# A change to a kernel

A Trainium2 kernel in raw Bass. Each change is traced through the code before it is run; then its result is given, and at the end why.

## The inputs

From the reference program:

~~~python
kernel_name = 'mk_cond_seq_d4_seqx_r8_df0d8f'
~~~

The reference program's inputs, by name, type and shape:

~~~text
x: float32 [8, 128, 128]
cond_1024: float32 [8, 128]
mask_BxS_ik0: int32 [8, 128]
L0_cond_wq: float32 [128, 128]
L0_cond_wk: float32 [32, 128]
L0_cond_wv: float32 [32, 128]
L0_cond_wo: float32 [128, 128]
L0_cond_w1: float32 [512, 128]
L0_cond_b1: float32 [512]
L0_cond_w2: float32 [128, 512]
L0_cond_b2: float32 [128]
L0_cond_wc: float32 [768, 128]
L0_cond_bc: float32 [768]
L1_cond_norm_g: float32 [128]
L1_cond_norm_b: float32 [128]
L1_cond_Wq: float32 [128, 128]
L1_cond_bq: float32 [128]
L1_cond_Wk: float32 [128, 128]
L1_cond_bk: float32 [128]
L1_cond_Wv: float32 [128, 128]
L1_cond_bv: float32 [128]
L1_cond_emb_W: float32 [128, 256]
L1_cond_emb_b: float32 [256]
L1_cond_sn_g: float32 [128]
L1_cond_sn_b: float32 [128]
L1_cond_out_W: float32 [128, 128]
L1_cond_out_b: float32 [128]
L2_cond_ln1_w: float32 [128]
L2_cond_ln1_b: float32 [128]
L2_cond_ln2_w: float32 [128]
L2_cond_ln2_b: float32 [128]
L2_cond_wq: float32 [128, 128]
L2_cond_bq: float32 [128]
L2_cond_wk: float32 [128, 128]
L2_cond_bk: float32 [128]
L2_cond_wv: float32 [128, 128]
L2_cond_bv: float32 [128]
L2_cond_wo: float32 [128, 128]
L2_cond_bo: float32 [128]
L2_cond_wt_attn: float32 [128, 256]
L2_cond_bt_attn: float32 [256]
L2_cond_wt_ffn: float32 [128, 256]
L2_cond_bt_ffn: float32 [256]
L2_cond_w1: float32 [128, 512]
L2_cond_b1: float32 [512]
L2_cond_w2: float32 [512, 128]
L2_cond_b2: float32 [128]
L3_cond_norm_w: float32 [128]
L3_cond_scale_w: float32 [128, 128]
L3_cond_scale_b: float32 [128]
L3_cond_shift_w: float32 [128, 128]
L3_cond_shift_b: float32 [128]
L3_cond_qkv_w: float32 [384, 128]
L3_cond_proj_w: float32 [128, 128]
L3_cond_proj_b: float32 [128]
L3_cond_mlp_w1: float32 [1024, 128]
L3_cond_mlp_b1: float32 [1024]
L3_cond_mlp_w2: float32 [128, 512]
L3_cond_mlp_b2: float32 [128]
~~~

## The kernel

This version passes the check below. Parts that the changes do not touch are left out, as marked.

~~~python
from contextlib import ExitStack
import concourse.bass as bass
from concourse import mybir
F32 = mybir.dt.float32
BF16 = mybir.dt.bfloat16
I32 = mybir.dt.int32
ALU = mybir.AluOpType
ACT = mybir.ActivationFunctionType
AX = mybir.AxisListType
B, T, D = 8, 128, 128
H, HD = 16, 8
GH = 4
NG = H // GH
U = 4
S = B // U
N = S * T
F = 512
FC = F // D
NATT = 3
NGROUPS = NATT * B * NG
NSEQ = NATT * B
MASKED = -1e30
WEIGHTS = [
    ("cond0", 6 * D), ("q0", D), ("k0", D), ("v0", D), ("o0", D), ("up0", F), ("down0", F),
    ("cond1", 2 * D), ("q1", D), ("k1", D), ("v1", D), ("o1", D),
# ... lines 26 to 28 left out
LOADS = [("cond0",), ("q0", "k0", "v0"), ("o0", "up0", "down0"), ("cond1", "q1", "k1", "v1", "o1"),
         ("cond2a", "cond2m", "q2", "k2", "v2", "o2"), ("up2", "down2"), ("cond3", "q3", "k3", "v3", "o3"),
         ("up3", "down3")]
VECTORS = [
# ... lines 33 to 35 left out
    ("bcond2a", 2), ("bcond2m", 2), ("bup2", FC), ("bdown2", 1),
    ("g3", 1), ("bcond3", 2), ("bo3", 1), ("bup3", 2 * FC), ("bdown3", 1),
]
CONST = 2 * D + GH + NG + S
NORMS = ["0a", "0m", "1a", "1s", "2a", "2m", "3a", "3m"]
EPS = 1e-5
EPS3 = 1e-6
def columns(items):
    at, out = 0, {}
    for name, n in items:
        out[name] = slice(at, at + n)
        at += n
    return out, at
WCOL, WTOTAL = columns(WEIGHTS)
VCOL, VTOTAL = columns(VECTORS)
def norm_steps(which, bank0, bank1):
    return [("stats", which, (bank0,)), ("normed", which, ()), ("turned", which, (bank1,))]
def plan():
    out = []
    def spread(u, first, step, steps):
        out.extend((first + i * step, u, *s) for i, s in enumerate(steps))
    for u in range(U):
        m = (u % 3,)
        first, step = [(-12, 1), (-11, 1), (-2, 1.5), (5, 1.5)][u]
# ... lines 60 to 79 left out
    for i, (_, u, kind, which, banks) in enumerate(out):
        if kind == "stats" and banks:
            upto = next(k for k, s in enumerate(out) if s[1:4] == (u, "normed", which))
            assert not any(set(s[4]) & set(banks) for s in out[i + 1:upto]), (u, which)
    return out
def build(nc, x_in, c_in, w_in, rows_in, mask_in, const_in, out):
    with ExitStack() as ctx:
        def sb(name, shape, dt=F32):
            return ctx.enter_context(nc.sbuf_tensor(name, shape, dt))
        def sem(name):
            return ctx.enter_context(nc.semaphore(name))
        def sems(name, n):
            return [sem(f"{name}{i}") for i in range(n)]
        w = sb("w", [128, WTOTAL])
        vec = sb("vec", [128, VTOTAL])
        rows = sb("rows", [128, 2, 1, D])
        mask_i = sb("mask_i", [128, B, T], I32)
        masked = sb("masked", [128, B, 1, T], BF16)
        first_row = sb("first_row", [128, T], BF16)
        const = sb("const", [128, CONST])
        ident = const[:, 0:D]
        blocks = const[:, D:2 * D]
        of_head = const[:, 2 * D:2 * D + GH]
        of_strip = const[:, 2 * D + GH:2 * D + GH + NG]
        minus_half = const[:, 2 * D + GH + NG:CONST]
        x_tok = sb("x_tok", [128, B, D])
        y_tok = sb("y_tok", [128, B, D])
        def per_unit(name, shape, n=U):
            tiles = [sb(f"{name}{i}", shape) for i in range(n)]
            return [tiles[u % n] for u in range(U)]
        xT = per_unit("xT", [128, S, T])
        xhat = per_unit("xhat", [128, S, D])
        hT = per_unit("hT", [128, S, T])
        qT = per_unit("qT", [128, S, T])
        kT = per_unit("kT", [128, S, T])
        q_strip = per_unit("q_strip", [128, S, NG, T])
        k_head = per_unit("k_head", [128, S, GH, T])
        v_pad = per_unit("v_pad", [128, S, H, 32])
        att = per_unit("att", [128, S, T])
        scaled = per_unit("scaled", [128, S, T], 2)
# ... lines 120 to 150 left out
        bq2_scaled = sb("bq2_scaled", [128, 1])
        bo2_full = sb("bo2_full", [128, 1])
        bup3_half = sb("bup3_half", [128, FC])
        probs = sb("probs", [128, 4, GH, T])
        probsT = sb("probsT", [128, 2, H, T])
        neg_max = sb("neg_max", [128, NGROUPS, GH])
        den = sb("den", [128, NSEQ, H])
        rden = sb("rden", [128, NSEQ, H, 1])
        rden_wide = sb("rden_wide", [128, 2, H, HD])
        rdenT = sb("rdenT", [128, 2, T])
        psum = [ctx.enter_context(nc.psum_tensor(f"ps{i}", [128, 512], F32)) for i in range(8)]
        ps_scores, ps_turned, ps_att, ps_dense = psum[0:2], psum[2:4], psum[4], psum[5:8]
        x_loaded, vec_loaded, const_loaded, row_loaded = sem("x_loaded"), sem("vec_loaded"), sem("const_loaded"), sem("row_loaded")
        w_loaded = sems("w_loaded", len(LOADS))
        stored = sem("stored")
        c_tanh_ready, silu_ready = sem("c_tanh_ready"), sem("silu_ready")
        cond_ready = sem("cond_ready")
        filled = sems("filled", 3)
        drained = sems("drained", 3)
        x_ready = sems("x_ready", U)
        var_ready, rstd_ready, xhat_ready = sems("var_ready", U), sems("rstd_ready", U), sems("xhat_ready", U)
        qk_ready = sems("qk_ready", U)
        lin_sub, lin_exp = sems("lin_sub", U), sems("lin_exp", U)
        lin_tanh, lin_silu = sems("lin_tanh", U), sems("lin_silu", U)
        gate_halves = sem("gate_halves")
        y_ready = sem("y_ready")
        scores_ready, max_ready, probs_ready = sem("scores_ready"), sem("max_ready"), sem("probs_ready")
        turned_ready, turned_read = sem("turned_ready"), sem("turned_read")
        rden_ready, att_ready, rdenT_ready, att_read = sem("rden_ready"), sem("att_ready"), sem("rdenT_ready"), sem("att_read")
        dve_own = sem("dve_own")
        STEPS = plan()
        FIRST, LAST = int(STEPS[0][0]) - 1, int(STEPS[-1][0]) + 2
        step_of = {(s[1], s[2], s[3]): s for s in STEPS}
        before, fills, drains, last_of = {}, {}, {}, {}
        n_fill, n_drain = [0, 0, 0], [0, 0, 0]
        SUMS = [("enter", 0), ("out", 0), ("down", 0), ("lin_out", 1), ("out", 2), ("down", 2), ("out", 3), ("down", 3)]
        BEFORE_NORM = {"0m": 2, "1a": 3, "2a": 4, "2m": 5, "3a": 6, "3m": 7}
# ... lines 188 to 196 left out
        gated_no = {s: i for i, s in enumerate(x for x in STEPS if x[2] == "gated")}
        def slots():
            for t in range(FIRST, LAST):
                yield t, [s for s in STEPS if int(s[0] - FIRST) + FIRST == t]
        def wait_done(eng, step, b):
            _, u, kind, arg, _ = step
            if (kind, arg) in SUMS:
                eng.wait_ge(x_ready[u], SUMS.index((kind, arg)) + 1)
            elif kind == "leave":
                eng.wait_ge(y_ready, u + 1)
            else:
                eng.wait_ge(drained[b], drains[step, b])
        def wait_written(eng, u, kind, arg):
            step = step_of[u, kind, arg]
            for b in step[4]:
                wait_done(eng, step, b)
        def wait_free(eng, step, b):
            if before[step, b] is not None:
                wait_done(eng, before[step, b], b)
        def wait_filled(eng, step, b):
            eng.wait_ge(filled[b], fills[step, b])
        def wait_weights(eng, name):
            eng.wait_ge(w_loaded[next(i for i, names in enumerate(LOADS) if name in names)], 16)
        def vcol(name, i=0):
            at = VCOL[name].start + i
            return vec[:, at:at + 1]
        def wcol(name, i=0):
            at = WCOL[name].start + i * D
            return w[:, at:at + D]
        def att_no(layer):
            return (0, 2, 3).index(layer)
        def group(g):
            a, r = divmod(g, B * NG)
            u, r = divmod(r, S * NG)
            return (0, 2, 3)[a], u, r // NG, r % NG
        def by_seq(tile):
            return tile.rearrange("p (s t) -> p s t", s=S)
        NO = {n: i for i, n in enumerate(NORMS)}
        block = ctx.enter_context(nc.Block())
        @block.sync
        def _(sp):
            sp.dma_start(vec[:, :], c_in).then_inc(vec_loaded, 16)
            sp.dma_start(x_tok[:, :, :], x_in.rearrange("b t d -> t b d")).then_inc(x_loaded, 16)
            for i in range(1, len(LOADS), 2):
                cols = slice(WCOL[LOADS[i][0]].start, WCOL[LOADS[i][-1]].stop)
                sp.dma_start(w[:, cols], w_in[:, cols]).then_inc(w_loaded[i], 16)
            for u in range(U):
                sp.wait_ge(y_ready, u + 1)
                sp.dma_start(out.rearrange("b t d -> t b d")[:, u * S:(u + 1) * S, :],
                             y_tok[:, u * S:(u + 1) * S, :]).then_inc(stored, 16)
            sp.wait_ge(stored, 16 * U)
        @block.gpsimd
        def _(pool):
            pool.dma_start(rows[:, :, :, :].rearrange("p a o d -> p (a o d)"), rows_in.partition_broadcast(128)).then_inc(row_loaded, 16)
            pool.dma_start(mask_i[:, :, :].rearrange("p b t -> p (b t)"), mask_in.partition_broadcast(128)).then_inc(row_loaded, 16)
            def power(u, which):
                pool.wait_ge(var_ready[u], NO[which] + 1)
                nc.gpsimd.tensor_tensor(rstd[:, u, :], base[:, u, :], minus_half, ALU.pow).then_inc(rstd_ready[u], 1)
            def operands(step):
                _, u, _, layer, (b,) = step
                wait_done(pool, step, b)
                for j in range(NG):
                    nc.gpsimd.tensor_scalar(q_strip[u][:, :, j, :], qT[u][:, :, :], of_strip[:, j:j + 1], 0.0,
                                            ALU.mult, ALU.add)
                for i in range(GH):
                    last = nc.gpsimd.tensor_scalar(k_head[u][:, :, i, :], kT[u][:, :, :], of_head[:, i:i + 1], 0.0,
                                                   ALU.mult, ALU.add)
                last.then_inc(qk_ready[u], 1)
            pool.wait_ge(const_loaded, 16)
            for t, steps in slots():
                for step in steps:
                    if step[2] == "stats":
                        power(step[1], step[3])
                    if step[2] == "lin_y":
                        power(step[1], "1s")
                    if step[2] == "qk":
                        operands(step)
        @block.scalar
        def _(act):
            cols = slice(WCOL[LOADS[0][0]].start, WCOL[LOADS[0][-1]].stop)
            act.dma_start(w[:, cols], w_in[:, cols]).then_inc(w_loaded[0], 16)
            act.dma_start(const[:, :], const_in).then_inc(const_loaded, 16)
            for i in range(2, len(LOADS), 2):
                cols = slice(WCOL[LOADS[i][0]].start, WCOL[LOADS[i][-1]].stop)
                act.dma_start(w[:, cols], w_in[:, cols]).then_inc(w_loaded[i], 16)
            act.wait_ge(vec_loaded, 16)
            nc.scalar.activation(c_tanh[:, :], vec[:, VCOL["c"]], ACT.Tanh, scale=0.5).then_inc(c_tanh_ready, 1)
            def exps(g):
                act.wait_ge(max_ready, g + 1)
                if g >= 4:
                    act.wait_ge(turned_ready, g - 3)
                for i in range(GH):
                    last = nc.scalar.activation(probs[:, g % 4, i, :], ps_scores[g % 2][:, i * T:(i + 1) * T], ACT.Exp,
                                                bias=neg_max[:, g, i:i + 1],
                                                accum_out=den[:, g // NG, GH * (g % NG) + i:GH * (g % NG) + i + 1])
                last.then_inc(probs_ready, 1)
            def inverse_sums(q):
                act.wait_ge(att_ready, q + 1)
                nc.scalar.activation(rdenT[:, q % 2, :], ps_att[:, T:2 * T], ACT.Copy).then_inc(rdenT_ready, 1)
            def dense(step):
                _, u, kind, arg, banks = step
                ps = [ps_dense[b] for b in banks]
                if kind == "enter":
                    wait_filled(act, step, banks[0])
                    nc.scalar.activation(xT[u][:, :, :], by_seq(ps[0][:, 0:N]), ACT.Copy).then_inc(x_ready[u], 1)
                if kind == "turned":
                    wait_filled(act, step, banks[0])
                    act.wait_ge(cond_ready, {"0": 1, "1": 2, "2": 4, "3": 5}[arg[0]])
                    for s in range(S):
                        i = S * u + s
                        last = nc.scalar.activation(hT[u][:, s, :], ps[0][:, s * T:(s + 1) * T], ACT.Identity,
                                                    scale=mod_a[:, NO[arg], i:i + 1], bias=mod_b[:, NO[arg], i:i + 1])
                    last.then_inc(drained[banks[0]], 1)
                    if arg == "1s":
                        wait_done(act, step, banks[0])
                        nc.scalar.activation(l_t[u][:, :, :], hT[u][:, :, :], ACT.Tanh).then_inc(lin_tanh[u], 1)
                if kind == "qk":
                    wait_filled(act, step, banks[0])
                    q, k = by_seq(ps[0][:, 0:N]), by_seq(ps[0][:, N:2 * N])
                    if arg == 2:
                        nc.scalar.activation(qT[u][:, :, :], q, ACT.Identity, scale=HD ** -0.5, bias=bq2_scaled[:, :])
                        last = nc.scalar.activation(kT[u][:, :, :], k, ACT.Identity, bias=vcol("bk2"))
                    else:
                        nc.scalar.activation(qT[u][:, :, :], q, ACT.Copy, scale=HD ** -0.5)
                        last = nc.scalar.activation(kT[u][:, :, :], k, ACT.Copy)
                    last.then_inc(drained[banks[0]], 1)
                if kind == "up":
                    for h in range(2):
                        wait_filled(act, step, banks[h])
                        for c in (2 * h, 2 * h + 1):
                            last = nc.scalar.activation(hid[u][:, c, :], ps[h][:, (c % 2) * N:(c % 2 + 1) * N], ACT.Gelu,
                                                        bias=vcol(f"bup{arg}", c))
                        last.then_inc(drained[banks[h]], 1)
                if kind == "gated":
                    n = gated_no[step]
                    wait_filled(act, step, banks[0])
                    if n >= 2:
                        prev = list(gated_no)[n - 2]
                        wait_done(act, prev, prev[4][0])
                    nc.scalar.activation(th[:, n % 2, :], ps[0][:, 0:N], ACT.Tanh, scale=0.5, bias=bup3_half[:, arg:arg + 1])
                    nc.scalar.activation(half[:, n % 2, :], ps[0][:, 0:N], ACT.Identity, scale=0.5,
                                         bias=bup3_half[:, arg:arg + 1]).then_inc(gate_halves, 1)
                if kind == "lin_qk":
                    act.wait_ge(lin_sub[u], 1)
                    nc.scalar.activation(l_e[u][:, 0, :, :], l_qs[u][:, :, :], ACT.Exp)
                    for s in range(S):
                        last = nc.scalar.activation(l_e[u][:, 1, s, :], l_k[u][:, s, :], ACT.Exp, bias=k_max[:, u, s:s + 1],
                                                    accum_out=k_sum[:, u, s:s + 1])
                    last.then_inc(lin_exp[u], 1)
                if kind == "lin_turn":
                    wait_filled(act, step, banks[0])
                    nc.scalar.activation(l_eT[u][:, :], ps[0][:, :], ACT.Copy).then_inc(drained[banks[0]], 1)
                if kind == "leave":
                    wait_filled(act, step, banks[0])
                    nc.scalar.activation(y_tok[:, u * S:(u + 1) * S, :], by_seq(ps[0][:, 0:N]), ACT.Copy).then_inc(y_ready, 1)
            for t, steps in slots():
                if 0 <= t < NGROUPS:
                    exps(t)
                if t >= 7 and (t - 7) % NG == 0 and (t - 7) // NG < NSEQ:
                    inverse_sums((t - 7) // NG)
                for step in steps:
                    dense(step)
        @block.vector
        def _(dve):
            own = [0]
            def link(ins):
                own[0] += 1
                ins.then_inc(dve_own, 1)
                dve.wait_ge(dve_own, own[0])
            for u in range(U):
                nc.vector.memset(v_pad[u][:, :, :, :], 0.0)
            link(nc.vector.memset(first_row[:, :], 0.0))
            nc.vector.memset(first_row[0:1, :], 1.0)
            dve.wait_ge(vec_loaded, 16)
            nc.vector.tensor_scalar(bq2_scaled[:, :], vcol("bq2"), HD ** -0.5, None, ALU.mult)
            nc.vector.tensor_scalar(bup3_half[:, :], vec[:, VCOL["bup3"].start:VCOL["bup3"].start + FC], 0.5, None, ALU.mult)
            link(nc.vector.tensor_scalar(c_half[:, :], vec[:, VCOL["c"]], 0.5, None, ALU.mult))
            dve.wait_ge(c_tanh_ready, 1)
            nc.vector.scalar_tensor_tensor(sil[:, :], c_tanh[:, :], 1.0, c_half[:, :], ALU.add, ALU.mult).then_inc(silu_ready, 1)
            def maxima(g):
                dve.wait_ge(scores_ready, g + 1)
                nc.vector.tensor_reduce(neg_max[:, g, :], ps_scores[g % 2][:, :].rearrange("p (h k) -> p h k", h=GH), AX.X,
                                        ALU.max, negate=True).then_inc(max_ready, 1)
            def turned_out(g):
                dve.wait_ge(turned_ready, g + 1)
                q = g // NG
                if q >= 2 and g % NG == 0:
                    dve.wait_ge(att_ready, q - 1)
                nc.vector.tensor_copy(probsT[:, q % 2, GH * (g % NG):GH * (g % NG + 1), :].rearrange("p h t -> p (h t)"),
                                      ps_turned[g % 2][:, :]).then_inc(turned_read, 1)
            def inverse(q):
                dve.wait_ge(probs_ready, NG * (q + 1))
                link(nc.vector.reciprocal(rden[:, q, :, 0], den[:, q, :]))
                if q >= 2:
                    dve.wait_ge(att_ready, q - 1)
                nc.vector.tensor_copy(rden_wide[:, q % 2, :, :], rden[:, q, :, :].broadcast_to([128, H, HD])).then_inc(rden_ready, 1)
            def normalise(q):
                _, u, s, _ = group(q * NG)
                dve.wait_ge(rdenT_ready, q + 1)
                nc.vector.tensor_tensor(att[u][:, s, :], ps_att[:, 0:T], rdenT[:, q % 2, :], ALU.mult).then_inc(att_read, 1)
            def statistics(u, which, src):
                for s in range(S):
# ... lines 399 to 403 left out
                if which[0] == "3":
                    link(nc.vector.tensor_tensor(base[:, u, :], mv[:, u, :, 0], mv[:, u, :, 0], ALU.mult))
                    link(nc.vector.tensor_tensor(base[:, u, :], base[:, u, :], mv[:, u, :, 1], ALU.add))
                    nc.vector.tensor_scalar(base[:, u, :], base[:, u, :], EPS3 * EPS3, None, ALU.max).then_inc(var_ready[u], 1)
                else:
                    nc.vector.tensor_scalar(base[:, u, :], mv[:, u, :, 1], EPS, None, ALU.add).then_inc(var_ready[u], 1)
            def row_source(u, which):
                if which == "0a":
                    return lambda s: x_tok[:, S * u + s, :]
                if which == "1s":
                    return lambda s: l_y[u][:, s, :]
                (b,) = step_of[u, "stats", which][4]
                return lambda s: ps_dense[b][:, s * T:(s + 1) * T]
            def add_scaled(step, name, gate):
                _, u, _, _, (b,) = step
                for s in range(S):
                    last = nc.vector.tensor_scalar(scaled[u][:, s, :], ps_dense[b][:, s * T:(s + 1) * T], vcol(name),
                                                   gate(S * u + s), ALU.add, ALU.mult)
                link(last)
                nc.vector.tensor_tensor(xT[u][:, :, :], xT[u][:, :, :], scaled[u][:, :, :], ALU.add).then_inc(x_ready[u], 1)
            def condition(step):
                _, _, _, arg, (b,) = step
                wait_filled(dve, step, b)
                ps = ps_dense[b]
                def plus_bias(first, n, name):
                    nc.vector.tensor_tensor(cnd[:, first:first + n, :], ps[:, 0:n * B].rearrange("p (i b) -> p i b", i=n),
                                            vec[:, VCOL[name]].rearrange("p (i o) -> p i o", o=1).broadcast_to([128, n, B]),
                                            ALU.add).then_inc(drained[b], 1)
                    wait_done(dve, step, b)
                def modulate(which, scale, shift, g, bias):
                    nc.vector.tensor_scalar(mod_a[:, NO[which], :], cnd[:, scale, :], 1.0, vcol(g), ALU.add, ALU.mult)
                    link(nc.vector.tensor_scalar(tmp[:, 0, :], cnd[:, scale, :], 1.0, vcol(bias), ALU.add, ALU.mult))
                    return nc.vector.tensor_tensor(mod_b[:, NO[which], :], tmp[:, 0, :], cnd[:, shift, :], ALU.add)
                if arg == "0":
                    plus_bias(0, 6, "bc0")
                    for which, i in (("0a", 0), ("0m", 3)):
                        nc.vector.tensor_scalar(mod_a[:, NO[which], :], cnd[:, i + 1, :], 1.0, None, ALU.add)
                        last = nc.vector.tensor_copy(mod_b[:, NO[which], :], cnd[:, i, :])
                    last.then_inc(cond_ready, 1)
                if arg == "1":
                    plus_bias(6, 2, "bcond1")
# ... lines 445 to 447 left out
                    for m in (mod_a, mod_b):
                        last = nc.vector.tensor_scalar(m[:, NO["1s"], :], m[:, NO["1s"], :], 0.5, None, ALU.mult)
                    last.then_inc(cond_ready, 1)
                if arg == "2a":
                    nc.vector.tensor_tensor(bo2_full[:, :], ps[:, 2 * B:2 * B + 1], vcol("bo2"), ALU.add)
                    plus_bias(8, 2, "bcond2a")
                    modulate("2a", 9, 8, "g2a", "b2a").then_inc(cond_ready, 1)
                if arg == "2m":
                    plus_bias(10, 2, "bcond2m")
                    modulate("2m", 11, 10, "g2m", "b2m").then_inc(cond_ready, 1)
                if arg == "3":
                    plus_bias(12, 2, "bcond3")
                    link(nc.vector.tensor_scalar(tmp[:, 1, :], cnd[:, 12, :], 1.0, 0.1, ALU.add, ALU.max))
                    for which in ("3a", "3m"):
                        nc.vector.tensor_scalar(mod_a[:, NO[which], :], tmp[:, 1, :], 10.0, vcol("g3"), ALU.min, ALU.mult)
                        last = nc.vector.tensor_copy(mod_b[:, NO[which], :], cnd[:, 13, :])
                    link(last)
                    dve.wait_ge(row_loaded, 32)
                    nc.vector.tensor_scalar(masked[:, :, 0, :], mask_i[:, :, :], 0.0, MASKED, ALU.is_equal, ALU.mult)\
                        .then_inc(cond_ready, 1)
            def dense(step):
                _, u, kind, arg, banks = step
                b = banks[0] if banks else None
# ... lines 471 to 517 left out
                if kind == "gated":
# ... lines 519 to 521 left out
                    nc.vector.scalar_tensor_tensor(hid[u][:, arg, :], ps[:, N:2 * N], vcol("bup3", FC + arg), silu_g[:, n % 2, :],
                                                   ALU.add, ALU.mult).then_inc(drained[b], 1)
                if kind == "lin_qk":
                    wait_filled(dve, step, b)
                    dve.wait_ge(row_loaded, 32)
                    nc.vector.tensor_tensor(l_q[u][:, :, :], by_seq(ps[:, 0:N]), rows[:, 0, :, :].broadcast_to([128, S, D]), ALU.add)
                    nc.vector.tensor_scalar(l_k[u][:, :, :], by_seq(ps[:, N:2 * N]), vcol("bk1"), None, ALU.add).then_inc(drained[b], 1)
                    wait_done(dve, step, b)
                    heads = l_q[u][:, :, :].rearrange("p s (h d) -> p (s h) d", d=HD)
                    nc.vector.tensor_reduce(k_max[:, u, :], l_k[u][:, :, :], AX.X, ALU.max, negate=True)
                    link(nc.vector.tensor_reduce(q_max[:, u, :], heads, AX.X, ALU.max, negate=True))
                    nc.vector.tensor_tensor(l_qs[u][:, :, :].rearrange("p s (h d) -> p (s h) d", d=HD), heads,
                                            q_max[:, u, :].rearrange("p (h o) -> p h o", o=1).broadcast_to([128, S * H, HD]),
                                            ALU.add).then_inc(lin_sub[u], 1)
                if kind == "lin_v":
                    wait_filled(dve, step, b)
# ... lines 538 to 550 left out
                if kind == "lin_y":
                    wait_filled(dve, step, b)
                    nc.vector.tensor_tensor(l_y[u][:, :, :].rearrange("p s (h d) -> p (s h) d", d=HD),
                                            ps[:, 0:N].rearrange("p (h d) -> p h d", d=HD),
                                            q_inv[:, u, :].rearrange("p (h o) -> p h o", o=1).broadcast_to([128, S * H, HD]),
                                            ALU.mult).then_inc(drained[b], 1)
                    wait_done(dve, step, b)
                    statistics(u, "1s", row_source(u, "1s"))
# ... lines 559 to 562 left out
            for t, steps in slots():
                if 0 <= t < NGROUPS:
                    maxima(t)
                if 2 <= t < NGROUPS + 2:
                    turned_out(t - 2)
                if t >= 5 and (t - 5) % NG == 0 and (t - 5) // NG < NSEQ:
                    inverse((t - 5) // NG)
                if t >= 7 and (t - 7) % NG == 0 and (t - 7) // NG < NSEQ:
                    normalise((t - 7) // NG)
                for step in steps:
                    dense(step)
        @block.tensor
        def _(pe):
            def scores(g):
                layer, u, s, j = group(g)
                if j == 0:
                    pe.wait_ge(qk_ready[u], att_no(layer) + 1)
                if g >= 2:
                    pe.wait_ge(probs_ready, g - 1)
                ps = ps_scores[g % 2]
                last = nc.tensor.matmul(ps[:, :], q_strip[u][:, s, j, :], k_head[u][:, s, :, :].rearrange("p h t -> p (h t)"),
                                        start=True, stop=layer != 3)
                if layer == 3:
                    pe.wait_ge(cond_ready, 5)
                    last = nc.tensor.matmul(ps[:, :].rearrange("p (h t) -> p h t", h=GH), first_row[:, :],
                                            masked[:, S * u + s, :, :].broadcast_to([128, GH, T]), start=False, stop=True)
                last.then_inc(scores_ready, 1)
            def turn(g):
                pe.wait_ge(probs_ready, g + 1)
                if g >= 2:
                    pe.wait_ge(turned_read, g - 1)
                for i in range(GH):
                    last = nc.tensor.transpose(ps_turned[g % 2][:, i * T:(i + 1) * T], probs[:, g % 4, i, :], ident)
                last.then_inc(turned_ready, 1)
            def values(q):
                layer, u, s, _ = group(q * NG)
                pe.wait_ge(turned_read, NG * (q + 1))
                wait_written(pe, u, "v", layer)
                if q >= 1:
                    pe.wait_ge(att_read, q)
                for i in range(GH):
                    for j in range(NG):
                        h = GH * j + i
                        nc.tensor.matmul(ps_att[32 * j:32 * j + 32, 0:T], v_pad[u][:, s, h, :], probsT[:, q % 2, h, :],
                                         start=i == 0, stop=i == GH - 1)
                pe.wait_ge(rden_ready, q + 1)
                nc.tensor.transpose(ps_att[:, T:2 * T], rden_wide[:, q % 2, :, :].rearrange("p h d -> p (h d)"), ident)\
                    .then_inc(att_ready, 1)
            def dense(step):
# ... lines 612 to 617 left out
                h_flat = flat(hT[u][:, :, :])
                def mm(out, lhsT, rhs, start=True, stop=True):
                    return nc.tensor.matmul(out, lhsT, rhs, start=start, stop=stop)
                if kind == "cond":
# ... lines 622 to 630 left out
                if kind == "enter":
                    pe.wait_ge(x_loaded, 16)
                    pe.wait_ge(const_loaded, 16)
                    for s in range(S):
                        last = nc.tensor.transpose(ps[:, s * T:(s + 1) * T], x_tok[:, S * u + s, :], ident)
# ... lines 636 to 641 left out
                if kind == "turned":
                    if arg in ("0a", "1s"):
                        pe.wait_ge(xhat_ready[u], 1 if arg == "0a" else 2)
                    else:
                        wait_written(pe, u, "stats", arg)
# ... lines 647 to 658 left out
                if kind == "out":
                    pe.wait_ge(att_read, B * att_no(arg) + S * (u + 1))
                    wait_weights(pe, f"o{arg}")
                    mm(ps[:, 0:N], wcol(f"o{arg}"), flat(att[u][:, :, :])).then_inc(filled[b], 1)
# ... lines 663 to 713 left out
            for t, steps in slots():
                if 0 <= t < NGROUPS:
                    scores(t)
                if 2 <= t < NGROUPS + 2:
                    turn(t - 2)
                if t >= 6 and (t - 6) % NG == 0 and (t - 6) // NG < NSEQ:
                    values((t - 6) // NG)
                for step in steps:
                    dense(step)
def kernel(**inputs):
    import numpy as np
    import concourse.bacc as bacc
    from concourse.bass_utils import run_bass_kernel_spmd
    def arr(name):
        return np.asarray(inputs[name])
    def cols(name):
        return arr(name).reshape(-1, 128).T
    def chunked(m):
        return m.reshape(-1, 128, m.shape[1]).transpose(1, 0, 2).reshape(128, -1)
    def per_query_head(m):
        return np.repeat(m.reshape(HD // 2, HD, D), GH, axis=0).reshape(D, D)
    qkv3 = arr("L3_cond_qkv_w")
    weights = {
        "cond0": arr("L0_cond_wc").T, "q0": arr("L0_cond_wq").T, "k0": per_query_head(arr("L0_cond_wk")).T,
        "v0": per_query_head(arr("L0_cond_wv")).T, "o0": arr("L0_cond_wo").T, "up0": arr("L0_cond_w1").T,
        "down0": chunked(arr("L0_cond_w2").T),
        "cond1": arr("L1_cond_emb_W"), "q1": arr("L1_cond_Wq"), "k1": arr("L1_cond_Wk"), "v1": arr("L1_cond_Wv"),
        "o1": arr("L1_cond_out_W"),
        "cond2a": arr("L2_cond_wt_attn"), "cond2m": arr("L2_cond_wt_ffn"), "q2": arr("L2_cond_wq"), "k2": arr("L2_cond_wk"),
        "v2": arr("L2_cond_wv"), "o2": arr("L2_cond_wo"), "up2": arr("L2_cond_w1"), "down2": chunked(arr("L2_cond_w2")),
        "cond3": np.concatenate([arr("L3_cond_scale_w").T, arr("L3_cond_shift_w").T], axis=1),
        "q3": qkv3[0:D].T, "k3": qkv3[D:2 * D].T, "v3": qkv3[2 * D:].T, "o3": arr("L3_cond_proj_w").T,
        "up3": arr("L3_cond_mlp_w1").T, "down3": chunked(arr("L3_cond_mlp_w2").T),
    }
    vectors = {
        "c": arr("cond_1024").T, "bc0": cols("L0_cond_bc"), "bup0": cols("L0_cond_b1"), "bdown0": cols("L0_cond_b2"),
        "g1": cols("L1_cond_norm_g"), "b1": cols("L1_cond_norm_b"), "bk1": cols("L1_cond_bk"), "bcond1": cols("L1_cond_emb_b"),
        "gs1": cols("L1_cond_sn_g"), "bs1": cols("L1_cond_sn_b"), "bo1": cols("L1_cond_out_b"),
        "g2a": cols("L2_cond_ln1_w"), "b2a": cols("L2_cond_ln1_b"), "g2m": cols("L2_cond_ln2_w"), "b2m": cols("L2_cond_ln2_b"),
        "bq2": cols("L2_cond_bq"), "bk2": cols("L2_cond_bk"), "bv2": cols("L2_cond_bv"), "bo2": cols("L2_cond_bo"),
        "bcond2a": cols("L2_cond_bt_attn"), "bcond2m": cols("L2_cond_bt_ffn"), "bup2": cols("L2_cond_b1"),
        "bdown2": cols("L2_cond_b2"), "g3": cols("L3_cond_norm_w"),
        "bcond3": np.concatenate([cols("L3_cond_scale_b"), cols("L3_cond_shift_b")], axis=1),
        "bo3": cols("L3_cond_proj_b"), "bup3": cols("L3_cond_mlp_b1"), "bdown3": cols("L3_cond_mlp_b2"),
    }
    head = np.arange(D) // HD
    const = np.concatenate([
        np.eye(D), head[:, None] == head[None, :], head[:, None] % GH == np.arange(GH)[None, :],
        head[:, None] // GH == np.arange(NG)[None, :], np.full((D, S), -0.5),
    ], axis=1).astype(np.float32)
    arrays = {
        "x": np.ascontiguousarray(arr("x")),
        "vectors": np.ascontiguousarray(np.concatenate([vectors[n] for n, _ in VECTORS], axis=1)),
        "weights": np.ascontiguousarray(np.concatenate([weights[n] for n, _ in WEIGHTS], axis=1)),
        "row_biases": np.concatenate([arr("L1_cond_bq"), arr("L1_cond_bv")]),
        "mask": np.ascontiguousarray(arr("mask_BxS_ik0")).reshape(-1),
        "constants": const,
    }
    nc = bacc.Bacc("TRN2", target_bir_lowering=False, num_devices=1)
    args = [nc.dram_tensor(n, a.shape, mybir.dt.from_np(a.dtype), kind="ExternalInput").ap() for n, a in arrays.items()]
    out = nc.dram_tensor("out", (B, T, D), F32, kind="ExternalOutput").ap()
    build(nc, *args, out)
    r = run_bass_kernel_spmd(nc, [arrays], core_ids=[0])
    return r.results[0]["out"]
~~~

## The check

Each version is built for the chip and then run in the instruction-level simulator with its race detector on. The run must end, and the outputs must be finite and agree with the reference within bounds. A version can fail by a data race, a semaphore race, a deadlock, NaN or inf, wrong values, a read of memory that it has not written, or a refusal by the build. The simulator fills memory that was never written with NaN and refuses most reads of bytes that still belong to an earlier tile. The race detector takes semaphore waits and drains, with what follows from them, as order. Queue order serves between TensorE's matmuls and transposes, except in the row-tile case below; on another engine it does not order a compute instruction's write after an earlier compute instruction's read, whatever the distance. It also counts as data races, when nothing orders them, two engines on one PSUM bank and 32-partition quadrant, reads included; two matmuls from different row tiles of one tiling mode into one bank and quadrant; and two Pool instructions in which different Q7 cores both read or both write the same 16 partitions, the cores being counted from each operand's start partition. A wait on an engine's compute instruction covers its earlier compute instructions. Most reads of SBUF or PSUM bytes last written under another tensor's name are refused, padding included.

## Change 1, to the kernel above

~~~diff
--- before.py
+++ after.py
@@ -2,7 +2,7 @@
 import concourse.bass as bass
 from concourse import mybir
 F32 = mybir.dt.float32
-BF16 = mybir.dt.bfloat16
+F32R = mybir.dt.float32r
 I32 = mybir.dt.int32
 ALU = mybir.AluOpType
 ACT = mybir.ActivationFunctionType
@@ -19,7 +19,13 @@
 NATT = 3
 NGROUPS = NATT * B * NG
 NSEQ = NATT * B
-MASKED = -1e30
+NSC, NTU = 3, 1
+LAG = 2
+TERMS = 3
+PARTS = 16 * 2 * TERMS
+STACKING = 16 * 2 * GH
+MASK_ROW = HD * TERMS
+MASKED = -2.0 ** 100
 WEIGHTS = [
     ("cond0", 6 * D), ("q0", D), ("k0", D), ("v0", D), ("o0", D), ("up0", F), ("down0", F),
     ("cond1", 2 * D), ("q1", D), ("k1", D), ("v1", D), ("o1", D),
@@ -36,7 +42,7 @@
     ("bcond2a", 2), ("bcond2m", 2), ("bup2", FC), ("bdown2", 1),
     ("g3", 1), ("bcond3", 2), ("bo3", 1), ("bup3", 2 * FC), ("bdown3", 1),
 ]
-CONST = 2 * D + GH + NG + S
+CONST = 2 * D + 1 + S
 NORMS = ["0a", "0m", "1a", "1s", "2a", "2m", "3a", "3m"]
 EPS = 1e-5
 EPS3 = 1e-6
@@ -82,7 +88,7 @@
             upto = next(k for k, s in enumerate(out) if s[1:4] == (u, "normed", which))
             assert not any(set(s[4]) & set(banks) for s in out[i + 1:upto]), (u, which)
     return out
-def build(nc, x_in, c_in, w_in, rows_in, mask_in, const_in, out):
+def build(nc, x_in, c_in, w_in, rows_in, mask_in, const_in, parts, out):
     with ExitStack() as ctx:
         def sb(name, shape, dt=F32):
             return ctx.enter_context(nc.sbuf_tensor(name, shape, dt))
@@ -94,26 +100,25 @@
         vec = sb("vec", [128, VTOTAL])
         rows = sb("rows", [128, 2, 1, D])
         mask_i = sb("mask_i", [128, B, T], I32)
-        masked = sb("masked", [128, B, 1, T], BF16)
-        first_row = sb("first_row", [128, T], BF16)
+        masked = sb("masked", [128, B, 1, T], F32R)
         const = sb("const", [128, CONST])
         ident = const[:, 0:D]
         blocks = const[:, D:2 * D]
-        of_head = const[:, 2 * D:2 * D + GH]
-        of_strip = const[:, 2 * D + GH:2 * D + GH + NG]
-        minus_half = const[:, 2 * D + GH + NG:CONST]
+        of_mask_row = const[:, 2 * D:2 * D + 1]
+        minus_half = const[:, 2 * D + 1:CONST]
         x_tok = sb("x_tok", [128, B, D])
         y_tok = sb("y_tok", [128, B, D])
-        def per_unit(name, shape, n=U):
-            tiles = [sb(f"{name}{i}", shape) for i in range(n)]
+        def per_unit(name, shape, n=U, dt=F32):
+            tiles = [sb(f"{name}{i}", shape, dt) for i in range(n)]
             return [tiles[u % n] for u in range(U)]
         xT = per_unit("xT", [128, S, T])
         xhat = per_unit("xhat", [128, S, D])
         hT = per_unit("hT", [128, S, T])
-        qT = per_unit("qT", [128, S, T])
-        kT = per_unit("kT", [128, S, T])
-        q_strip = per_unit("q_strip", [128, S, NG, T])
-        k_head = per_unit("k_head", [128, S, GH, T])
+        qkT = per_unit("qkT", [128, 2, S, T], 2)
+        qk_high = per_unit("qk_high", [128, 2, N], 2, F32R)
+        qk_low = per_unit("qk_low", [128, 2, N], 2, F32R)
+        q_stack = per_unit("q_stack", [128, NG, N], 2, F32R)
+        k_stack = per_unit("k_stack", [128, NG, GH, N], 2, F32R)
         v_pad = per_unit("v_pad", [128, S, H, 32])
         att = per_unit("att", [128, S, T])
         scaled = per_unit("scaled", [128, S, T], 2)
@@ -159,7 +164,7 @@
         rden_wide = sb("rden_wide", [128, 2, H, HD])
         rdenT = sb("rdenT", [128, 2, T])
         psum = [ctx.enter_context(nc.psum_tensor(f"ps{i}", [128, 512], F32)) for i in range(8)]
-        ps_scores, ps_turned, ps_att, ps_dense = psum[0:2], psum[2:4], psum[4], psum[5:8]
+        ps_scores, ps_turned, ps_att, ps_dense = psum[0:NSC], psum[NSC:NSC + NTU], psum[4], psum[5:8]
         x_loaded, vec_loaded, const_loaded, row_loaded = sem("x_loaded"), sem("vec_loaded"), sem("const_loaded"), sem("row_loaded")
         w_loaded = sems("w_loaded", len(LOADS))
         stored = sem("stored")
@@ -169,7 +174,10 @@
         drained = sems("drained", 3)
         x_ready = sems("x_ready", U)
         var_ready, rstd_ready, xhat_ready = sems("var_ready", U), sems("rstd_ready", U), sems("xhat_ready", U)
-        qk_ready = sems("qk_ready", U)
+        split_high, split_low = sem("split_high"), sem("split_low")
+        parts_stored, stacked = sems("parts_stored", 2), sems("stacked", 2)
+        mask_ready, mask_stacked = sem("mask_ready"), sems("mask_stacked", 2)
+        stacks_cleared, ones_ready = sem("stacks_cleared"), sem("ones_ready")
         lin_sub, lin_exp = sems("lin_sub", U), sems("lin_exp", U)
         lin_tanh, lin_silu = sems("lin_tanh", U), sems("lin_silu", U)
         gate_halves = sem("gate_halves")
@@ -229,6 +237,9 @@
             a, r = divmod(g, B * NG)
             u, r = divmod(r, S * NG)
             return (0, 2, 3)[a], u, r // NG, r % NG
+        def done(t, after):
+            q, r = divmod(t - after, NG)
+            return q if r == 0 and 0 <= q < NSEQ else None
         def by_seq(tile):
             return tile.rearrange("p (s t) -> p s t", s=S)
         NO = {n: i for i, n in enumerate(NORMS)}
@@ -240,10 +251,42 @@
             for i in range(1, len(LOADS), 2):
                 cols = slice(WCOL[LOADS[i][0]].start, WCOL[LOADS[i][-1]].stop)
                 sp.dma_start(w[:, cols], w_in[:, cols]).then_inc(w_loaded[i], 16)
-            for u in range(U):
-                sp.wait_ge(y_ready, u + 1)
-                sp.dma_start(out.rearrange("b t d -> t b d")[:, u * S:(u + 1) * S, :],
-                             y_tok[:, u * S:(u + 1) * S, :]).then_inc(stored, 16)
+            def stack(u, layer):
+                n = U * att_no(layer) + u
+                scratch = parts[n % 2]
+                high, low = qk_high[u][:, :, :].bitcast(F32), qk_low[u][:, :, :].bitcast(F32)
+                if n >= 2:
+                    sp.wait_ge(stacked[n % 2], STACKING * (n // 2))
+                sp.wait_ge(split_high, n + 1)
+                for first, a, t in ((high, 0, 0), (high, 1, 0), (high, 0, 1), (high, 1, 2)):
+                    sp.dma_start(scratch[a, :, t, :], first[:, a, :]).then_inc(parts_stored[n % 2], 16)
+                sp.wait_ge(split_low, n + 1)
+                for a, t in ((0, 2), (1, 1)):
+                    sp.dma_start(scratch[a, :, t, :], low[:, a, :]).then_inc(parts_stored[n % 2], 16)
+                if n < 2:
+                    sp.wait_ge(stacks_cleared, 1)
+                else:
+                    sp.wait_ge(scores_ready, S * NG * (n - 1))
+                sp.wait_ge(parts_stored[n % 2], PARTS * (n // 2 + 1))
+                rows_of = scratch.rearrange("a (j i d) t n -> a i (d t) j n", j=NG, i=GH)
+                for i in range(GH):
+                    strip = slice(32 * i, 32 * i + HD * TERMS)
+                    sp.dma_start(k_stack[u][strip, :, i, :].bitcast(F32), rows_of[1, i]).then_inc(stacked[n % 2], 16)
+                    sp.dma_start(q_stack[u][strip, :, :].bitcast(F32), rows_of[0, i]).then_inc(stacked[n % 2], 16)
+                if layer == 3:
+                    sp.wait_ge(mask_ready, 1)
+                    for j in range(NG):
+                        sp.dma_start(k_stack[u][MASK_ROW:MASK_ROW + 1, j, :, :].bitcast(F32),
+                                     masked[MASK_ROW:MASK_ROW + 1, S * u:S * (u + 1), 0, :].rearrange("p s t -> p (s t)")
+                                     .rearrange("p (o n) -> p o n", o=1).broadcast_to([1, GH, N]).bitcast(F32)).then_inc(mask_stacked[n % 2], 16)
+            for _, steps in slots():
+                for _, u, kind, arg, _ in steps:
+                    if kind == "qk":
+                        stack(u, arg)
+                    if kind == "leave":
+                        sp.wait_ge(y_ready, u + 1)
+                        sp.dma_start(out.rearrange("b t d -> t b d")[:, u * S:(u + 1) * S, :],
+                                     y_tok[:, u * S:(u + 1) * S, :]).then_inc(stored, 16)
             sp.wait_ge(stored, 16 * U)
         @block.gpsimd
         def _(pool):
@@ -252,16 +295,17 @@
             def power(u, which):
                 pool.wait_ge(var_ready[u], NO[which] + 1)
                 nc.gpsimd.tensor_tensor(rstd[:, u, :], base[:, u, :], minus_half, ALU.pow).then_inc(rstd_ready[u], 1)
-            def operands(step):
+            def split(step):
                 _, u, _, layer, (b,) = step
+                n = U * att_no(layer) + u
+                if n >= 2:
+                    pool.wait_ge(parts_stored[n % 2], PARTS * (n // 2))
                 wait_done(pool, step, b)
-                for j in range(NG):
-                    nc.gpsimd.tensor_scalar(q_strip[u][:, :, j, :], qT[u][:, :, :], of_strip[:, j:j + 1], 0.0,
-                                            ALU.mult, ALU.add)
-                for i in range(GH):
-                    last = nc.gpsimd.tensor_scalar(k_head[u][:, :, i, :], kT[u][:, :, :], of_head[:, i:i + 1], 0.0,
-                                                   ALU.mult, ALU.add)
-                last.then_inc(qk_ready[u], 1)
+                both = qkT[u][:, :, :, :].rearrange("p a s t -> p a (s t)")
+                nc.gpsimd.tensor_copy(qk_high[u][:, :, :], both).then_inc(split_high, 1)
+                pool.wait_ge(split_high, n + 1)
+                nc.gpsimd.tensor_tensor(qk_low[u][:, :, :], both, qk_high[u][:, :, :].bitcast(F32), ALU.subtract)\
+                    .then_inc(split_low, 1)
             pool.wait_ge(const_loaded, 16)
             for t, steps in slots():
                 for step in steps:
@@ -270,7 +314,7 @@
                     if step[2] == "lin_y":
                         power(step[1], "1s")
                     if step[2] == "qk":
-                        operands(step)
+                        split(step)
         @block.scalar
         def _(act):
             cols = slice(WCOL[LOADS[0][0]].start, WCOL[LOADS[0][-1]].stop)
@@ -286,7 +330,7 @@
                 if g >= 4:
                     act.wait_ge(turned_ready, g - 3)
                 for i in range(GH):
-                    last = nc.scalar.activation(probs[:, g % 4, i, :], ps_scores[g % 2][:, i * T:(i + 1) * T], ACT.Exp,
+                    last = nc.scalar.activation(probs[:, g % 4, i, :], ps_scores[g % NSC][:, i * T:(i + 1) * T], ACT.Exp,
                                                 bias=neg_max[:, g, i:i + 1],
                                                 accum_out=den[:, g // NG, GH * (g % NG) + i:GH * (g % NG) + i + 1])
                 last.then_inc(probs_ready, 1)
@@ -311,14 +355,17 @@
                         wait_done(act, step, banks[0])
                         nc.scalar.activation(l_t[u][:, :, :], hT[u][:, :, :], ACT.Tanh).then_inc(lin_tanh[u], 1)
                 if kind == "qk":
+                    n = U * att_no(arg) + u
+                    if n >= 2:
+                        act.wait_ge(split_low, n - 1)
                     wait_filled(act, step, banks[0])
                     q, k = by_seq(ps[0][:, 0:N]), by_seq(ps[0][:, N:2 * N])
                     if arg == 2:
-                        nc.scalar.activation(qT[u][:, :, :], q, ACT.Identity, scale=HD ** -0.5, bias=bq2_scaled[:, :])
-                        last = nc.scalar.activation(kT[u][:, :, :], k, ACT.Identity, bias=vcol("bk2"))
+                        nc.scalar.activation(qkT[u][:, 0, :, :], q, ACT.Identity, scale=HD ** -0.5, bias=bq2_scaled[:, :])
+                        last = nc.scalar.activation(qkT[u][:, 1, :, :], k, ACT.Identity, bias=vcol("bk2"))
                     else:
-                        nc.scalar.activation(qT[u][:, :, :], q, ACT.Copy, scale=HD ** -0.5)
-                        last = nc.scalar.activation(kT[u][:, :, :], k, ACT.Copy)
+                        nc.scalar.activation(qkT[u][:, 0, :, :], q, ACT.Copy, scale=HD ** -0.5)
+                        last = nc.scalar.activation(qkT[u][:, 1, :, :], k, ACT.Copy)
                     last.then_inc(drained[banks[0]], 1)
                 if kind == "up":
                     for h in range(2):
@@ -352,8 +399,8 @@
             for t, steps in slots():
                 if 0 <= t < NGROUPS:
                     exps(t)
-                if t >= 7 and (t - 7) % NG == 0 and (t - 7) // NG < NSEQ:
-                    inverse_sums((t - 7) // NG)
+                if done(t, LAG + 5) is not None:
+                    inverse_sums(done(t, LAG + 5))
                 for step in steps:
                     dense(step)
         @block.vector
@@ -365,8 +412,12 @@
                 dve.wait_ge(dve_own, own[0])
             for u in range(U):
                 nc.vector.memset(v_pad[u][:, :, :, :], 0.0)
-            link(nc.vector.memset(first_row[:, :], 0.0))
-            nc.vector.memset(first_row[0:1, :], 1.0)
+            for u in range(2):
+                nc.vector.memset(k_stack[u][:, :, :, :].bitcast(F32), 0.0)
+            dve.wait_ge(const_loaded, 16)
+            for u in range(2):
+                last = nc.vector.tensor_copy(q_stack[u][:, :, :], of_mask_row.rearrange("p (a o) -> p a o", a=1).broadcast_to([128, NG, N]))
+            last.then_inc(stacks_cleared, 1)
             dve.wait_ge(vec_loaded, 16)
             nc.vector.tensor_scalar(bq2_scaled[:, :], vcol("bq2"), HD ** -0.5, None, ALU.mult)
             nc.vector.tensor_scalar(bup3_half[:, :], vec[:, VCOL["bup3"].start:VCOL["bup3"].start + FC], 0.5, None, ALU.mult)
@@ -375,7 +426,7 @@
             nc.vector.scalar_tensor_tensor(sil[:, :], c_tanh[:, :], 1.0, c_half[:, :], ALU.add, ALU.mult).then_inc(silu_ready, 1)
             def maxima(g):
                 dve.wait_ge(scores_ready, g + 1)
-                nc.vector.tensor_reduce(neg_max[:, g, :], ps_scores[g % 2][:, :].rearrange("p (h k) -> p h k", h=GH), AX.X,
+                nc.vector.tensor_reduce(neg_max[:, g, :], ps_scores[g % NSC][:, :].rearrange("p (h k) -> p h k", h=GH), AX.X,
                                         ALU.max, negate=True).then_inc(max_ready, 1)
             def turned_out(g):
                 dve.wait_ge(turned_ready, g + 1)
@@ -383,7 +434,7 @@
                 if q >= 2 and g % NG == 0:
                     dve.wait_ge(att_ready, q - 1)
                 nc.vector.tensor_copy(probsT[:, q % 2, GH * (g % NG):GH * (g % NG + 1), :].rearrange("p h t -> p (h t)"),
-                                      ps_turned[g % 2][:, :]).then_inc(turned_read, 1)
+                                      ps_turned[g % NTU][:, :]).then_inc(turned_read, 1)
             def inverse(q):
                 dve.wait_ge(probs_ready, NG * (q + 1))
                 link(nc.vector.reciprocal(rden[:, q, :, 0], den[:, q, :]))
@@ -461,10 +512,10 @@
                     for which in ("3a", "3m"):
                         nc.vector.tensor_scalar(mod_a[:, NO[which], :], tmp[:, 1, :], 10.0, vcol("g3"), ALU.min, ALU.mult)
                         last = nc.vector.tensor_copy(mod_b[:, NO[which], :], cnd[:, 13, :])
-                    link(last)
+                    last.then_inc(cond_ready, 1)
                     dve.wait_ge(row_loaded, 32)
                     nc.vector.tensor_scalar(masked[:, :, 0, :], mask_i[:, :, :], 0.0, MASKED, ALU.is_equal, ALU.mult)\
-                        .then_inc(cond_ready, 1)
+                        .then_inc(mask_ready, 1)
             def dense(step):
                 _, u, kind, arg, banks = step
                 b = banks[0] if banks else None
@@ -563,36 +614,34 @@
             for t, steps in slots():
                 if 0 <= t < NGROUPS:
                     maxima(t)
-                if 2 <= t < NGROUPS + 2:
-                    turned_out(t - 2)
-                if t >= 5 and (t - 5) % NG == 0 and (t - 5) // NG < NSEQ:
-                    inverse((t - 5) // NG)
-                if t >= 7 and (t - 7) % NG == 0 and (t - 7) // NG < NSEQ:
-                    normalise((t - 7) // NG)
+                if LAG <= t < NGROUPS + LAG:
+                    turned_out(t - LAG)
+                if done(t, LAG + 3) is not None:
+                    inverse(done(t, LAG + 3))
+                if done(t, LAG + 5) is not None:
+                    normalise(done(t, LAG + 5))
                 for step in steps:
                     dense(step)
         @block.tensor
         def _(pe):
             def scores(g):
                 layer, u, s, j = group(g)
-                if j == 0:
-                    pe.wait_ge(qk_ready[u], att_no(layer) + 1)
-                if g >= 2:
-                    pe.wait_ge(probs_ready, g - 1)
-                ps = ps_scores[g % 2]
-                last = nc.tensor.matmul(ps[:, :], q_strip[u][:, s, j, :], k_head[u][:, s, :, :].rearrange("p h t -> p (h t)"),
-                                        start=True, stop=layer != 3)
-                if layer == 3:
-                    pe.wait_ge(cond_ready, 5)
-                    last = nc.tensor.matmul(ps[:, :].rearrange("p (h t) -> p h t", h=GH), first_row[:, :],
-                                            masked[:, S * u + s, :, :].broadcast_to([128, GH, T]), start=False, stop=True)
+                if j == 0 and s == 0:
+                    pe.wait_ge(stacked[u % 2], STACKING * ((U * att_no(layer) + u) // 2 + 1))
+                    if layer == 3:
+                        pe.wait_ge(mask_stacked[u % 2], 16 * NG * (u // 2 + 1))
+                if g >= NSC:
+                    pe.wait_ge(probs_ready, g - NSC + 1)
+                ps = ps_scores[g % NSC]
+                last = nc.tensor.matmul(ps[:, :], q_stack[u][:, j, s * T:(s + 1) * T], k_stack[u][:, j, :, s * T:(s + 1) * T],
+                                        start=True, stop=True)
                 last.then_inc(scores_ready, 1)
             def turn(g):
                 pe.wait_ge(probs_ready, g + 1)
-                if g >= 2:
-                    pe.wait_ge(turned_read, g - 1)
+                if g >= NTU:
+                    pe.wait_ge(turned_read, g - NTU + 1)
                 for i in range(GH):
-                    last = nc.tensor.transpose(ps_turned[g % 2][:, i * T:(i + 1) * T], probs[:, g % 4, i, :], ident)
+                    last = nc.tensor.transpose(ps_turned[g % NTU][:, i * T:(i + 1) * T], probs[:, g % 4, i, :], ident)
                 last.then_inc(turned_ready, 1)
             def values(q):
                 layer, u, s, _ = group(q * NG)
@@ -714,10 +763,10 @@
             for t, steps in slots():
                 if 0 <= t < NGROUPS:
                     scores(t)
-                if 2 <= t < NGROUPS + 2:
-                    turn(t - 2)
-                if t >= 6 and (t - 6) % NG == 0 and (t - 6) // NG < NSEQ:
-                    values((t - 6) // NG)
+                if LAG <= t < NGROUPS + LAG:
+                    turn(t - LAG)
+                if done(t, LAG + 4) is not None:
+                    values(done(t, LAG + 4))
                 for step in steps:
                     dense(step)
 def kernel(**inputs):
@@ -758,8 +807,7 @@
     }
     head = np.arange(D) // HD
     const = np.concatenate([
-        np.eye(D), head[:, None] == head[None, :], head[:, None] % GH == np.arange(GH)[None, :],
-        head[:, None] // GH == np.arange(NG)[None, :], np.full((D, S), -0.5),
+        np.eye(D), head[:, None] == head[None, :], np.arange(D)[:, None] == MASK_ROW, np.full((D, S), -0.5),
     ], axis=1).astype(np.float32)
     arrays = {
         "x": np.ascontiguousarray(arr("x")),
@@ -772,6 +820,7 @@
     nc = bacc.Bacc("TRN2", target_bir_lowering=False, num_devices=1)
     args = [nc.dram_tensor(n, a.shape, mybir.dt.from_np(a.dtype), kind="ExternalInput").ap() for n, a in arrays.items()]
     out = nc.dram_tensor("out", (B, T, D), F32, kind="ExternalOutput").ap()
-    build(nc, *args, out)
+    parts = nc.dram_tensor("parts", (2, 2, D, TERMS, N), F32, kind="Internal").ap()
+    build(nc, *args, parts, out)
     r = run_bass_kernel_spmd(nc, [arrays], core_ids=[0])
     return r.results[0]["out"]
~~~

### Trace

1. Inventory.
 - Constants: `BF16` becomes `F32R`; `NSC, NTU = 3, 1`, `LAG=2`, `PARTS=96`, `STACKING=128`, `MASK_ROW=24`, `MASKED=-2**100`; `CONST` is 2D+1+S.
 - SBUF: `first_row`, `qT`, `kT`, `q_strip`, `k_head` go; `qkT`, `qk_high`, `qk_low`, `q_stack`, `k_stack` come, two copies each; `masked` is F32R.
 - PSUM: scores in banks 0-2, turned in bank 3.
 - Semaphores: `split_high/low`, `parts_stored[2]`, `stacked[2]`, `mask_ready`, `mask_stacked[2]`, `stacks_cleared` and an unused `ones_ready`; `qk_ready` goes.
 - SP: `stack`, output stores moved into the slots. Pool: `split`. ACT: qk writes `qkT` after a `split_low` wait. DVE: stack initialisation, mask signal. PE: one score matmul. Host: constant column and DRAM `parts`.

2. Increment totals. `stack` issues 4+2 DMAs to `parts_stored`, 96 = `PARTS`. It issues 2·4 to `stacked`, 128 = `STACKING`. Mask DMAs are 4, so 64 = `16 * NG`. Since n = 4·att_no+u, n%2 = u%2, so semaphore and tile parity agree. The PE waits for 128·(n//2+1): n=0 gives 128, n=5 gives 384, n=11 gives 768. `mask_stacked[u % 2]` gives 64 for u=0,1 and 128 for u=2,3. These match the totals.

3. Can increments from two rounds mix below a DMA total? The Trainium skill's DMA page says only the full count means all data landed. The next `parts_stored` round on a parity needs `split_high` n+3, which Pool issues after `parts_stored >= PARTS*(n//2+1)`. The next `stacked` round follows `scores_ready >= 8*(n+1)`, reached only after PE passed its own wait. Rounds do not overlap.

4. Races on the split tiles. ACT writes `qkT[n%2]` after `split_low >= n-1`, hence Pool's instructions of index n-2 and earlier are done. Pool overwrites `qk_high` after `parts_stored >= 96*(n//2)`. Did the Pool subtraction of n-2 finish reading `qk_high`? Those 96 include the low DMAs, which waited for `split_low` n-1, so yes. Within one split, `pool.wait_ge(split_high, n + 1)` orders copy before subtract; all operands start at partition 0, so the cores share no partitions.

5. DRAM scratch. SP writes `parts[n%2]` after `stacked >= 128*(n//2)`, all loads of n-2. Loads wait for the full 96 stores. That satisfies the skill's DMA rule that a dependent DMA waits on completion.

6. Stack contents. `(j i d)` splits the 128 rows as head 4j+i, d=0..7. `(d t)` merges strides 3N and N, giving 24 rows; source `[24,4,256]` matches `k_stack[u][strip, :, i, :]` and `q_stack[u][strip, :, :]`. Strips begin at 0, 32, 64, 96. Terms: q = high, high, low; k = high, low, high; products hh, hl, lh. Apart from the mask row in layer 3, block i of k is nonzero only on strip i, so column block i is head 4j+i, the order that `values` uses.

7. Padding bytes. Who writes rows 24..31 of each strip before PE reads 128 partitions? DVE memsets all of `k_stack` and copies `of_mask_row` over all of `q_stack`; `stacks_cleared` rides on the last copy and SP waits for it at n=0 and 1. Later n inherit that order. DVE waited for `const_loaded` first. Row 24 of q is 1, k is 0 there until layer 3.

8. Mask. `masked[24:25, 2u:2u+2]` becomes `[1,256]`, then `[1,4,256]`, written to row 24, outside strip 0's 0..23. SP waited for `mask_ready` and, at n=8, `scores_ready` 56. `partition_broadcast` made every partition alike. -2^100 is a power of two, exact under rounding, and absorbs the score as -1e30 did; a fully masked row gives equal scores and exp(0), finite.

9. Reuse of the stacks. At n=2 SP waits `scores_ready` 8, groups 0..7, those of n=0. At n=11 it waits for 80, groups up to 79, all of n=9. Correct.

10. PSUM. `scores(3)` waits `probs_ready` 1, exps of group 0; `scores(95)` waits 93, group 92. Exps waited for `max_ready`, so DVE's read is covered too. `turn(1)` waits `turned_read` 1; `turn(95)` waits 95. Banks 0-2 and 3 are disjoint from 4 and 5-7. Turned copies in slot t serve `turn(t-2)`, so one slot suffices.

11. Timing helpers. `done(t,7)` at t=7 gives 0, tested with `is not None`; at t=99, 23; at t=103, 24 is rejected. `LAG+3`, `+4`, `+5` are the old 5, 6, 7.

12. Cycles. SP `stack(n)` waits for groups through 8n-9; PE up to there needs stacks up to n-1. Could a Pool stall stop PE? `split(n)` needs the parts of n-2, which follow `stack(n-3)`, needing groups through slot 8n-33. For n≥4, qk(n) follows attention of n-4, later than slot 8n-33. ACT's wait on split n-2 is weaker. A `leave` store on SP waits for work in its own slot, whose scores use qk steps already passed. The slot order itself is partly left out (plan), and is not guessed at.

13. Removed blocks. `link(memset first_row)` also covered the `v_pad` memsets; `link` on `c_half` still covers these and `bq2_scaled`. Replacing `link(last)` by `cond_ready` still covers both modulations; the next instruction does not read them. PE's `cond_ready` 5 wait is replaced by `mask_stacked`, which follows `mask_ready`.

14. Legality. Both matmul operands are F32R, 128 stationary columns, 512 outputs, one bank. `out` is `[128,512]` against a `[128,4,128]` moving pattern: counts agree; whether the builder demands equal ranks the Trainium skill does not say. DMAs bitcast both sides to F32, so the skill's DMA-page rule that a float32r destination casts (GpSimd only) is not triggered. The high and low words were already rounded by Pool's F32R outputs, so bytes moved are rounded values.

15. Space. Old: 8+16+16+2+0.25 = 42.25 KiB. New: 4+4+4+8+32+4 = 56 KiB. Growth is 13.75 KiB; printed tiles come to roughly 164 KiB, with lines 120 to 150 left out, so the total cannot be formed. This remains a risk.

16. Weighing. No race, count error or unwritten read survives. The riskiest new access is the DMA overwrite of `k_stack` while earlier scores may be reading, closed by `sp.wait_ge(scores_ready, S * NG * (n - 1))`. Residual doubt lies in the build: the space and the rank of the matmul output. The forecast is a pass.

Verdict before the run: it passes the check (chance of passing: 78 in 100).

### Result

The version passed the check.

## Why change 1 passed

A near version failed with a semaphore race:

~~~text
SemaphoreRace: SP (I-86) increments semaphore 141:stacked from 128 to 144 and is not ordered after PE (I-2748)'s wait for it >= 128, which can be met by SP (I-68) (incremented it to 16), SP (I-69) (incremented it to 32), SP (I-70) (incremented it to 48), SP (I-71) (incremented it to 64), SP (I-72) (incremented it to 80), SP (I-73) (incremented it to 96), SP (I-74) (incremented it to 112), SP (I-75) (incremented it to 128) and also by SP (I-69) (incremented it to 32), SP (I-70) (incremented it to 48), SP (I-71) (incremented it to 64), SP (I-72) (incremented it to 80), SP (I-73) (incremented it to 96), SP (I-74) (incremented it to 112), SP (I-75) (incremented it to 128) and this update: on har [cut]
~~~

From that version to this one:

~~~diff
--- before.py
+++ after.py
@@ -176,5 +176,6 @@
         var_ready, rstd_ready, xhat_ready = sems("var_ready", U), sems("rstd_ready", U), sems("xhat_ready", U)
         split_high, split_low = sem("split_high"), sem("split_low")
-        parts_stored, stacked, mask_ready, mask_stacked = sem("parts_stored"), sem("stacked"), sem("mask_ready"), sem("mask_stacked")
+        parts_stored, stacked = sems("parts_stored", 2), sems("stacked", 2)
+        mask_ready, mask_stacked = sem("mask_ready"), sems("mask_stacked", 2)
         stacks_cleared, ones_ready = sem("stacks_cleared"), sem("ones_ready")
         lin_sub, lin_exp = sems("lin_sub", U), sems("lin_exp", U)
@@ -256,21 +257,21 @@
                 high, low = qk_high[u][:, :, :].bitcast(F32), qk_low[u][:, :, :].bitcast(F32)
                 if n >= 2:
-                    sp.wait_ge(stacked, STACKING * (n - 1))
+                    sp.wait_ge(stacked[n % 2], STACKING * (n // 2))
                 sp.wait_ge(split_high, n + 1)
                 for first, a, t in ((high, 0, 0), (high, 1, 0), (high, 0, 1), (high, 1, 2)):
-                    sp.dma_start(scratch[a, :, t, :], first[:, a, :]).then_inc(parts_stored, 16)
+                    sp.dma_start(scratch[a, :, t, :], first[:, a, :]).then_inc(parts_stored[n % 2], 16)
                 sp.wait_ge(split_low, n + 1)
                 for a, t in ((0, 2), (1, 1)):
-                    sp.dma_start(scratch[a, :, t, :], low[:, a, :]).then_inc(parts_stored, 16)
+                    sp.dma_start(scratch[a, :, t, :], low[:, a, :]).then_inc(parts_stored[n % 2], 16)
                 if n < 2:
                     sp.wait_ge(stacks_cleared, 1)
                 else:
                     sp.wait_ge(scores_ready, S * NG * (n - 1))
-                sp.wait_ge(parts_stored, PARTS * (n + 1))
+                sp.wait_ge(parts_stored[n % 2], PARTS * (n // 2 + 1))
                 rows_of = scratch.rearrange("a (j i d) t n -> a i (d t) j n", j=NG, i=GH)
                 for i in range(GH):
                     strip = slice(32 * i, 32 * i + HD * TERMS)
-                    sp.dma_start(k_stack[u][strip, :, i, :].bitcast(F32), rows_of[1, i]).then_inc(stacked, 16)
-                    sp.dma_start(q_stack[u][strip, :, :].bitcast(F32), rows_of[0, i]).then_inc(stacked, 16)
+                    sp.dma_start(k_stack[u][strip, :, i, :].bitcast(F32), rows_of[1, i]).then_inc(stacked[n % 2], 16)
+                    sp.dma_start(q_stack[u][strip, :, :].bitcast(F32), rows_of[0, i]).then_inc(stacked[n % 2], 16)
                 if layer == 3:
                     sp.wait_ge(mask_ready, 1)
@@ -278,5 +279,5 @@
                         sp.dma_start(k_stack[u][MASK_ROW:MASK_ROW + 1, j, :, :].bitcast(F32),
                                      masked[MASK_ROW:MASK_ROW + 1, S * u:S * (u + 1), 0, :].rearrange("p s t -> p (s t)")
-                                     .rearrange("p (o n) -> p o n", o=1).broadcast_to([1, GH, N]).bitcast(F32)).then_inc(mask_stacked, 16)
+                                     .rearrange("p (o n) -> p o n", o=1).broadcast_to([1, GH, N]).bitcast(F32)).then_inc(mask_stacked[n % 2], 16)
             for _, steps in slots():
                 for _, u, kind, arg, _ in steps:
@@ -299,5 +300,5 @@
                 n = U * att_no(layer) + u
                 if n >= 2:
-                    pool.wait_ge(parts_stored, PARTS * (n - 1))
+                    pool.wait_ge(parts_stored[n % 2], PARTS * (n // 2))
                 wait_done(pool, step, b)
                 both = qkT[u][:, :, :, :].rearrange("p a s t -> p a (s t)")
@@ -627,7 +628,7 @@
                 layer, u, s, j = group(g)
                 if j == 0 and s == 0:
-                    pe.wait_ge(stacked, STACKING * (U * att_no(layer) + u + 1))
+                    pe.wait_ge(stacked[u % 2], STACKING * ((U * att_no(layer) + u) // 2 + 1))
                     if layer == 3:
-                        pe.wait_ge(mask_stacked, 16 * NG * (u + 1))
+                        pe.wait_ge(mask_stacked[u % 2], 16 * NG * (u // 2 + 1))
                 if g >= NSC:
                     pe.wait_ge(probs_ready, g - NSC + 1)
~~~

The easiest place to break was the counting of DMA completions for two stacks in flight. `stack(n)` issues eight DMAs into the stacks, each adding 16 to `stacked`, and PE waits for the total before it reads `k_stack` and `q_stack`.

In the near version one `stacked` served both parities. SP (I-68) to (I-75) raise it to 128, and SP (I-86), from the next stack, raises it to 144. Nothing made that next stack wait for PE's wait on 128 or for the first stack's eight DMAs: at n=1 SP waits only for `stacks_cleared`, the splits and its own parts. The message says the wait for 128 could be met with I-86's increment and without I-68's. PE could then read a strip whose load had not landed. The Trainium skill's DMA page states the same rule: with two DMAs in flight on one semaphore, a later one's early completions can fill the count.

Here the increments go to `stacked[n % 2]`. The next ones on that parity come from `stack(n+2)`, behind `sp.wait_ge(scores_ready, S * NG * (n - 1))`, which at index n+2 asks for 8(n+1) score groups. PE reaches that only after its own wait on stack n. `parts_stored[n % 2]` is kept apart by Pool's wait before `split_high`, and `mask_stacked[n % 2]` follows the same `scores_ready` wait.

On a chip. No chip run of this version is shown, and a pass in the simulator leaves that open.

The trace in hindsight. The forecast was right. Step 3 decided it: it asked whether rounds mix below a DMA total, and closed `parts_stored` through Pool's wait and `stacked` through `scores_ready`. Step 2 had the totals right: 96, 128, 64. Step 3 did not name `mask_stacked`, which the same `scores_ready` wait covers.

Step 12 is false at "needs stacks up to n-1": group 8n-9 is the last group of stack n-2, so PE up to there needs stacks only up to n-2. The slip is on the safe side and leaves the conclusion standing. Its slot 8n-33 is right: the waits of `stack(n-3)` ask for `scores_ready` 8(n-4), whose last group is 8n-33.

The pass settles step 14's doubt over operand ranks and step 15's over space. Step 12 rested partly on slot times in the left-out plan.

To carry over. When DMAs of successive rounds increment one semaphore and a consumer waits for each round's total, check that no DMA of the next round can be issued before either the consumer's wait on the current total has passed or the current round's DMAs have all completed; otherwise give each round in flight its own semaphore, as the skill's DMA page says.
